# Gated decayed multi-head attention followed by a routed mixture-of-experts block

A Trainium2 kernel in raw Bass, and a series of changes to it. Each change is traced through the code, then its result is given.

The kernel walks 16 sequences of 256 tokens, and within each one eight quads of four heads, as a software pipeline in which each compute engine runs its own `step(b, q)`. The `sp` queue loads weights, decay tables and tokens; `act` and `dve` split the weights into high and low fp16 parts; `pe` projects and attends; `act` applies the activations; `dve` applies decay and gating and does the routing arithmetic; `pool` accumulates the squares for the norm. After the sequences, expert pairs are streamed through a ring of eight buffers, rows are gathered and scatter-added by indirect DMA, and a final normalisation writes `out`. Tensors passed between engines are ordered by explicit semaphores; in the sequences most awaited values are computed from `b`, `q` and the running quad index. The first sequence is unrolled in Python, sequences 1 to 15 run in a hardware loop, and a last unrolled pass drains the pipeline.

## The inputs

The reference program's inputs, by name, type and shape:

~~~text
L0_attn_hidden_states: float32 [16, 256, 256]
L0_attn_qkv_w: float32 [6144, 256]
L0_attn_out_w: float32 [256, 2048]
L0_attn_gate_w: float32 [2048, 256]
L0_attn_norm_w: float32 [2048]
L0_ffn_gate_w: float32 [256, 64]
L0_ffn_bias: float32 [64]
L0_ffn_w_gate: float32 [64, 256, 96]
L0_ffn_w_up: float32 [64, 256, 96]
L0_ffn_w_down: float32 [64, 96, 256]
L0_ffn_ws_gate: float32 [256, 96]
L0_ffn_ws_up: float32 [256, 96]
L0_ffn_ws_down: float32 [96, 256]
~~~

## The kernel

This version passes the check below. Parts that the changes do not touch are left out, as marked.

~~~python
import concourse.bass as bass
from concourse import mybir
from contextlib import ExitStack
F32 = mybir.dt.float32
F16 = mybir.dt.float16
U32 = mybir.dt.uint32
ALU = mybir.AluOpType
ACT = mybir.ActivationFunctionType
P = 128
SEQS, T, HID = 16, 256, 256
TOK = SEQS * T
HEADS, HD = 32, 64
INNER = HEADS * HD
QH = 4
NQ = HEADS // QH
STEPS = SEQS * NQ
NT = T // P
NC = HID // P
QW, GW, OW = NC * 3 * 256, NC * 256, 2 * HID
PREP = QW + GW + OW
W_SCALE = 1024.0
EPS = 1e-5
EXP, TOPK, GROUPS, TOPG, FF = 64, 6, 8, 4, 96
CAP = 2 * ((2 * 128) * TOPK // EXP)
ROUTE_SCALE = 2.5
PAIRS = EXP // 2
ROW = HID + EXP
BANDS = 112
BAND = 64
NEG = -1e30
FAR = 8192.0
RING = 8
AHEAD = 6
OUTBUF = 4
PAIR_W = 2 * 2 * NC * FF + 2 * HID
FIN = 2
FINALS = TOK // P // FIN
FACT = 4
SH = 256
LN1_LINKS, ROUTE_LINKS, FIND_LINKS = 3, 14, 5
PARTS = 4
PART = NC * 256
EARLY = 3
def parts_split(quad, part):
    steps = PARTS + 1 if quad < EARLY else 2
    before = quad * (PARTS + 1) if quad < EARLY else EARLY * (PARTS + 1) + (quad - EARLY) * 2
    return before + (part + 1 if quad < EARLY else (1 if part < PARTS else steps))
def split_ranges(quad):
    return [(i * PART, (i + 1) * PART) for i in range(PARTS)] if quad < EARLY else [(0, PARTS * PART)]
def wait(eng, sem, value):
    if not (isinstance(value, int) and value <= 0):
        eng.wait_ge(sem, value)
def wait_apart(eng, passed, *waits):
    for sem, v in waits:
        wait(eng, sem, v)
    eng.sem_inc(passed, 1)
class Chain:
    def __init__(self, eng, sem, before, passed=None):
        self.eng, self.sem, self.before, self.n, self.passed = eng, sem, before, 0, passed
    def link(self, instruction):
        self.n += 1
        instruction.then_inc(self.sem, 1)
        if self.passed is None:
            self.eng.wait_ge(self.sem, self.before + self.n)
        else:
            wait_apart(self.eng, self.passed, (self.sem, self.before + self.n))
def block_kernel(nc, x, xT, wprep, normw, decay, eye, tri, w_router, bias2, w_shared, w_shared_down,
                 w_experts, w_down, slot_consts, out):
    grows = nc.dram_tensor("gather_rows", (TOK, ROW), F32, kind="Internal").ap()
    sums = nc.dram_tensor("sums", (2 * TOK + P, HID), F32, kind="Internal").ap()
# ... lines 71 to 74 left out
    with ExitStack() as ctx:
        def sb(name, shape, dt=F32):
            return ctx.enter_context(nc.sbuf_tensor(f"sb_{name}", shape, dt))
        def sem(name):
            return ctx.enter_context(nc.semaphore(name))
        W = sb("W", [P, 2 * NQ * (QW + GW)], F16)
# ... lines 81 to 83 left out
        D = sb("D", [P, NQ, QH * T])
# ... lines 85 to 96 left out
        gt = [sb(f"gt{i}", [P, 2 * T]) for i in range(2)]
        S = sb("S", [P, QH, T + P])
        y32 = sb("y32", [P, 2 * T])
        yh = sb("yh", [P, 2 * T], F16)
        yl = sb("yl", [P, 2 * T], F16)
        sq = sb("sq", [P, 2 * T])
        acc = sb("acc", [P, 2 * T])
        o32 = sb("o32", [P, NT, HID])
        z = sb("z", [P, NT, HID])
        ssv = sb("ssv", [P, NT])
        rstd1 = sb("rstd1", [P, NT])
        mhalf = sb("mhalf", [P, FIN])
        st6 = sb("st6", [P, 2, FIN, 6])
# ... lines 110 to 163 left out
        def carve(parts, bufs, n):
            at.append(at[-1] + bufs * n)
            return flat[0:parts, at[-2]:at[-1]].rearrange("p (s n) -> p s n", s=bufs)
# ... lines 167 to 179 left out
        CHUNK = FIN * HID
# ... lines 181 to 190 left out
        pQ, pK, pV, pG, pS0, pS1, pC, pO = [
            ctx.enter_context(nc.psum_tensor(n, [P, 512], F32))
# ... lines 193 to 196 left out
        s_init = sem("s_init")
        s_tri = sem("s_tri")
        s_nwin, s_nw = sem("s_nwin"), sem("s_nw")
        s_mhalf = sem("s_mhalf")
        s_part = [sem(f"s_part{i}") for i in range(PARTS)]
        s_stage = [sem(f"s_stage{i}") for i in range(2)]
        s_decay = [sem(f"s_decay{i}") for i in range(NQ)]
        s_wh, s_wl = sem("s_wh"), sem("s_wl")
        s_xin = sem("s_xin")
        s_xh = sem("s_xh")
        s_x = sem("s_x")
        s_xn = sem("s_xn")
        s_q, s_k, s_v, s_g = sem("s_q"), sem("s_k"), sem("s_v"), sem("s_g")
# ... lines 210 to 213 left out
        s_S = sem("s_S")
        s_Sm = sem("s_Sm")
        s_C = sem("s_C")
        s_y = sem("s_y")
        s_yh, s_yl = sem("s_yh"), sem("s_yl")
        s_sq = sem("s_sq")
        s_acc = sem("s_acc")
        s_D = sem("s_D")
        s_oe = sem("s_oe")
        s_ss, s_sse = sem("s_ss"), sem("s_sse")
        s_rstd1 = sem("s_rstd1")
        s_ln1 = sem("s_ln1")
        s_z = sem("s_z")
# ... lines 227 to 252 left out
        HALF = [(0, 64), (64, 128)]
        def has(g):
            return not isinstance(g, int) or 0 <= g < STEPS
        def sequences(eng, step):
            for q in range(NQ):
                step(0, q)
            with eng.Fori(1, SEQS) as b:
                for q in range(NQ):
                    step(b, q)
            for q in range(NQ):
                step(SEQS, q)
        def behind(b):
            return not (isinstance(b, int) and b == 0)
        @block.sync
        def _(sp):
            def load_weights(Q):
                if Q >= 2:
                    sp.wait_ge(s_wl, parts_split(Q - 2, PARTS))
                sp.dma_start(stage[:, Q % 2, :], wprep[Q]).then_inc(s_stage[Q % 2], 16)
            def load_decays(Q):
                sp.dma_start(D[:, Q, :], decay[Q]).then_inc(s_decay[Q], 16)
            sp.dma_start(xs[:, :].rearrange("p (c n) -> p c n", c=NC), xT_t[0]).then_inc(s_xin, 16)
            for i in range(PARTS):
                sp.dma_start(stage[:, 0, i * PART:(i + 1) * PART], wprep[0][:, i * PART:(i + 1) * PART]).then_inc(s_part[i], 16)
            sp.dma_start(nw[:, :], normw).then_inc(s_nwin, 16)
            sp.dma_start(stage[:, 0, PARTS * PART:PREP], wprep[0][:, PARTS * PART:PREP]).then_inc(s_stage[0], 16)
            load_weights(1)
            load_decays(0)
            load_weights(2)
            load_decays(1)
            small = [(ident[:, :], eye), (triu32[:, :], tri), (wr[:, :, :], w_router), (b2[:, :, :], bias2),
                     (wsh[:, :, :], w_shared), (wsd[:, :], w_shared_down), (slotc[:, :], slot_consts)]
            sp.wait_ge(s_x, 1)
            sp.dma_start(xs[:, :].rearrange("p (c n) -> p c n", c=NC), xT_t[1]).then_inc(s_xin, 16)
            load_decays(2)
            for Q in range(3, NQ):
# ... lines 289 to 291 left out
                sp.dma_start(dst, src).then_inc(s_const, 16)
            sp.wait_ge(s_init, 1)
            for i in range(2):
                sp.dma_start(sums[TOK * i:TOK * (i + 1), :].rearrange("(p k) n -> p (k n)", p=P).rearrange("p (r m) -> p r m", m=HID),
                             zeros[:, :].unsqueeze(1).broadcast_to([P, TOK // P, HID])).then_inc(s_zero, 16)
            sp.dma_start(sums[2 * TOK:2 * TOK + P, :], zeros[:, :]).then_inc(s_rows, 16)
            def load_tokens(b):
                sp.wait_ge(s_z, b)
                sp.dma_start(xn[:, :, :], x_t[bass.ds(b - 1, 1)].rearrange("o p t n -> (o p) t n")).then_inc(s_xn, 16)
            def store_rows(b):
                sp.wait_ge(s_w, b)
                sp.dma_start(rows_t[bass.ds(b - 1, 1)].rearrange("o p t n -> (o p) t n"), xr[:, :, :]).then_inc(s_rows, 16)
            with sp.Fori(1, SEQS) as b:
                sp.wait_ge(s_x, b + 1)
                ahead = (b + 1) % SEQS
                sp.dma_start(xs[:, :].rearrange("p (c n) -> p c n", c=NC),
                             xT_t[bass.ds(ahead, 1)].rearrange("o p c n -> (o p) c n")).then_inc(s_xin, 16)
                load_tokens(b)
                store_rows(b)
            load_tokens(SEQS)
            def load_pair(p, r):
                one = bass.ds(p, 1)
                sp.dma_start(ring[r][:, 0:4 * NC * FF], w_experts[one].rearrange("o p n -> (o p) n")).then_inc(s_ring[r], 16)
                sp.dma_start(ring[r][0:FF, 4 * NC * FF:PAIR_W], w_down[one].rearrange("o p n -> (o p) n")).then_inc(s_ring[r], 16)
            def load_tile(j, r):
                sp.dma_start(x1s[:, r, :], tiles[bass.ds(j, 1)].rearrange("o p n -> (o p) n")).then_inc(s_tile[r], 16)
            sp.wait_ge(s_g, STEPS)
            for r in range(in_d, RING):
                load_pair(r, r)
            sp.wait_ge(s_rows, 16 * SEQS)
            for r in range(RING):
                load_tile(r, r)
            sp.wait_ge(s_Sm, 2 * STEPS)
            for r in range(in_d):
                load_pair(r, r)
            store_rows(SEQS)
            sp.wait_ge(s_rows, 16 * (SEQS + 1))
            with sp.Fori(0, PAIRS // RING - 1) as i:
                for r in range(RING):
                    before = RING * i + r
                    sp.wait_ge(s_md, before + 1)
                    load_pair(before + RING, r)
                    sp.wait_ge(s_sho, before + 1)
                    load_tile(before + RING, r)
            parts = [a.rearrange("(c k p) n -> c p k n", p=P, k=FIN) for a in (sums[0:TOK, :], sums[TOK:2 * TOK, :], out)]
# ... lines 337 to 346 left out
        def _(pe):
            def group(dst, terms, **kw):
                for i, (a, m) in enumerate(terms):
                    last = nc.tensor.matmul(dst, a, m, start=(i == 0), stop=(i == len(terms) - 1), **kw)
                return last
            PASSES = [(0, 0), (1, 0), (0, 1)]
            def tokens(b, part, c, t0, n):
                at = (b % 2) * (NC * T) + (c * T + t0)
                return (xh, xl)[part][:, bass.ds(at, n)]
            def weights(part, q, col, n):
                return Wv[:, part, q, col:col + n]
            def transposed(b, q, bank, cols):
                for u in range(2):
                    last = group(bank[:, u * T:(u + 1) * T],
                                 [(weights(w, q, cols(c) + u * P, P), tokens(b, t, c, 0, T))
                                  for c in range(NC) for w, t in PASSES])
                return last
            def weights_split(b, q, part):
                if isinstance(b, int) and b == 0:
                    pe.wait_ge(s_wl, parts_split(q, part))
            def project_q(b, q, g):
                weights_split(b, q, 0)
                if q == 0:
                    pe.wait_ge(s_x, b + 1)
                wait(pe, s_qe, g)
                transposed(b, q, pQ, lambda c: c * 256).then_inc(s_q, 1)
            def project_k(b, q, g):
                weights_split(b, q, 1)
                wait(pe, s_ke, g)
                transposed(b, q, pK, lambda c: PART + c * 256).then_inc(s_k, 1)
            def project_v(b, q, g):
                weights_split(b, q, 2)
                wait(pe, s_ve, g)
                for t in range(NT):
                    last = group(pV[:, t * T:(t + 1) * T],
                                 [(tokens(b, tk, c, t * P, P), weights(w, q, 2 * PART + c * 256, QH * HD))
                                  for c in range(NC) for w, tk in PASSES])
                last.then_inc(s_v, 1)
            def project_gate(b, q, g):
                weights_split(b, q, 3)
                wait(pe, s_ge, g)
                transposed(b, q, pG, lambda c: 3 * PART + c * 256).then_inc(s_g, 1)
            def scores(q, h, u):
                if u == 0:
                    pe.wait_ge(s_q2, h + 1)
                    pe.wait_ge(s_k2, h + 1)
                    wait(pe, s_Sm, 2 * h)
                else:
                    pe.wait_ge(s_Sm, 2 * h + 1)
# ... lines 396 to 402 left out
            def attention(q, h):
                pe.wait_ge(s_Sm, 2 * h + 2)
                pe.wait_ge(s_ve, h + 1)
                wait(pe, s_sq, h)
                i = q % 2
                for u in range(2):
# ... lines 409 to 416 left out
            def output(b, q, h):
                pe.wait_ge(s_yl, h + 1)
                if q == 0:
                    wait(pe, s_oe, b)
                for u in range(2):
                    for t in range(NT):
# ... lines 423 to 428 left out
            def piece(b, q, h):
                if q in (1, 2, 3, 5):
                    wait(pe, s_sq, h)
                if q == 1:
                    pe.wait_ge(s_acc, 8 * b)
                    for t in range(NT):
                        last = group(pC[:, t:t + 1], [(acc[:, u * T + t * P:u * T + (t + 1) * P], ones[:, 0:1]) for u in range(2)])
                    last.then_inc(s_ss, 1)
                if q == 2:
                    pe.wait_ge(s_x1, b)
                    for t in range(NT):
                        for c in range(NC):
                            last = nc.tensor.transpose(pC[:, c * T + t * P:c * T + (t + 1) * P],
                                                       xr[:, t, c * P:(c + 1) * P], ident[:, :])
                    last.then_inc(s_T, 1)
                if q == 3:
                    pe.wait_ge(s_x1T, b)
                    for t in range(NT):
                        last = group(pC[:, t * EXP:(t + 1) * EXP],
                                     [(x1T[:, c, t * P:(t + 1) * P], wr[:, c, :]) for c in range(NC)])
                    last.then_inc(s_r, 1)
                if q == 5:
                    pe.wait_ge(s_mask, b)
                    nc.tensor.matmul(pC[0:EXP, 0:T], mask[:, 0, :], triu[:, 0:T], start=True, stop=False)
                    nc.tensor.matmul(pC[0:EXP, P:T], mask[:, 1, :], triu[:, 0:P], start=False, stop=True).then_inc(s_cum, 1)
            def bank_of_attention(b, q):
                done = {2: s_sse, 3: s_x1T, 4: s_th, 6: s_cume}.get(q)
                if behind(b) and done is not None:
                    pe.wait_ge(done, b)
            def step(b, q):
                g = b * NQ + q
                if isinstance(b, int) and b == 0 and q == NQ - 1:
                    pe.wait_ge(s_const, 16 * 7)
                    pe.wait_ge(s_tri, 1)
                if isinstance(b, int) and b == SEQS and q >= 2:
                    piece(b, q, STEPS)
                    return
                if has(g):
                    project_q(b, q, g)
                    project_k(b, q, g)
                if has(g - 2):
                    bank_of_attention(b, q)
                    attention((q - 2) % NQ, g - 2)
                if has(g):
                    project_v(b, q, g)
                    project_gate(b, q, g)
                if has(g - 1):
                    scores((q - 1) % NQ, g - 1, 0)
                if has(g - 2):
                    output(b, (q - 2) % NQ, g - 2)
                if has(g - 1):
                    scores((q - 1) % NQ, g - 1, 1)
                if behind(b):
                    piece(b, q, g - 1)
# ... lines 483 to 487 left out
            def transpose_tokens(p, r):
                pe.wait_ge(s_tile[r], 16 * (p // RING + 1) if isinstance(p, int) else p * 2 + (16 - 2 * r))
                pe.wait_ge(s_gath[r], 16 * (p // RING + 1) if isinstance(p, int) else p * 2 + (16 - 2 * r))
                wait(pe, s_xgT, p - 1)
                for c in range(NC):
                    nc.tensor.transpose(pT[r % 2][:, SH + c * P:SH + (c + 1) * P], x1s[:, r, c * P:(c + 1) * P], ident[:, :])
                for c in range(NC):
                    last = nc.tensor.transpose(pT[r % 2][:, c * P:c * P + BANDS], xg[:, r, c * P:(c + 1) * P],
                                               ident[0:BANDS, 0:BANDS])
                last.then_inc(s_mT, 1)
# ... lines 498 to 509 left out
            def transpose_inner(p, r):
                pe.wait_ge(s_mh, p + 1)
                wait(pe, s_mhT, p - 1)
                nc.tensor.transpose(pHT[r % 2][0:FF, 0:BANDS], mh[:, r % 2, :], ident[0:BANDS, 0:BANDS]).then_inc(s_mht, 1)
            def down(p, r):
                pe.wait_ge(s_mhT, p + 1)
                wait(pe, s_sho, p - 1)
                nc.tensor.matmul(pDn[r % 2][:, SH:SH + HID], sh[:, r % OUTBUF, :], wsd[:, :], start=True, stop=True)
                for e in range(2):
                    last = nc.tensor.matmul(pDn[r % 2][BAND * e:BAND * e + CAP, 0:HID], mhT[:, r % 2, BAND * e:BAND * e + CAP],
                                            ring_d[r][:, e, :], start=True, stop=True)
                last.then_inc(s_md, 1)
# ... lines 522 to 544 left out
        def _(act):
            def split_weights(Q, parts=range(PARTS + 1)):
                i = Q % 2
                if Q > 0 and 0 in parts:
                    act.wait_ge(s_stage[i], 16 * (Q // 2 + 1))
                for n, (a, z_) in enumerate(split_ranges(Q)):
                    if n not in parts:
                        continue
                    if Q == 0:
                        act.wait_ge(s_part[n], 16)
                    nc.scalar.activation(Wv[:, 0, Q, a:z_], stage[:, i, a:z_], ACT.Copy, scale=W_SCALE).then_inc(s_wh, 1)
                if PARTS not in parts:
                    return
                if Q == 0:
                    act.wait_ge(s_stage[i], 16)
                    act.wait_ge(s_nw, 1)
                for u in range(2):
                    a = QW + GW + u * HID
                    last = nc.scalar.activation(Wo[:, 0, Q, u * HID:(u + 1) * HID], stage[:, i, a:a + HID],
                                                ACT.Copy, scale=nw[:, 2 * Q + u:2 * Q + u + 1])
                last.then_inc(s_wh, 1)
            def act_q(q, g):
                act.wait_ge(s_q, g + 1)
                wait(act, s_q2, g)
                wait(act, s_S, 2 * (g - 1))
                nc.scalar.activation(q32[:, :, :], pQ[:, :].rearrange("p (u n) -> p u n", u=2), ACT.Silu, scale=1 / W_SCALE)
                for e, (a, z_) in enumerate(HALF):
                    src = pQ[a:z_, :].rearrange("p (u n) -> p u n", u=2)
                    for lo, hi in HALF:
                        last = nc.scalar.activation(q2h[q % 2][lo:hi, :, e, :], src, ACT.Silu, scale=1 / W_SCALE)
                last.then_inc(s_qe, 1)
            def act_k(q, g):
                act.wait_ge(s_k, g + 1)
                wait(act, s_k2, g)
                a, b_ = [pK[lo:hi, :].rearrange("p (u n) -> p u n", u=2) for lo, hi in HALF]
                nc.scalar.activation(k32[:, :, :], pK[:, :].rearrange("p (u n) -> p u n", u=2), ACT.Silu, scale=1 / W_SCALE)
                nc.scalar.activation(k2[q % 2][0:64, :, 0, :], a, ACT.Silu, scale=1 / W_SCALE)
                nc.scalar.activation(k2[q % 2][0:64, :, 1, :], b_, ACT.Silu, scale=1 / W_SCALE)
                nc.scalar.activation(khB[64:128, :, :], b_, ACT.Silu, scale=1 / W_SCALE).then_inc(s_ke, 1)
            def act_v(q, g):
                act.wait_ge(s_v, g + 1)
                wait(act, s_C, g - 1)
                nc.scalar.activation(v32[q % 2][:, :, :].rearrange("p t n -> p (t n)"), pV[:, :], ACT.Silu,
                                     scale=1 / W_SCALE).then_inc(s_ve, 1)
            def act_gate(q, g):
                act.wait_ge(s_g, g + 1)
                wait(act, s_y, g - 1)
                nc.scalar.activation(gt[q % 2][:, :], pG[:, :], ACT.Tanh, scale=0.5 / W_SCALE).then_inc(s_ge, 1)
            def act_y(h):
                act.wait_ge(s_y, h + 1)
                wait(act, s_D, h)
                nc.scalar.activation(yh[:, :], y32[:, :], ACT.Copy).then_inc(s_yh, 1)
                wait(act, s_acc, h)
                nc.scalar.activation(sq[:, :], pC[:, :], ACT.Square).then_inc(s_sq, 1)
            def piece(b, q):
                if q == 3:
                    act.wait_ge(s_T, b)
                    nc.scalar.activation(x1T[:, :, :].rearrange("p c n -> p (c n)"), pC[:, :], ACT.Copy).then_inc(s_x1T, 1)
                if q == 4:
                    act.wait_ge(s_r, b)
                    nc.scalar.activation(th[:, :, :].rearrange("p t n -> p (t n)"), pC[:, 0:NT * EXP], ACT.Tanh,
                                         scale=0.5).then_inc(s_th, 1)
            def step(b, q):
                g = b * NQ + q
                if behind(b):
                    piece(b, q)
                early = isinstance(b, int) and b == 0 and q + 1 < EARLY
                if isinstance(b, int) and b == 0 and EARLY <= q + 1 < NQ:
                    split_weights(q + 1)
                if has(g):
                    act_q(q, g)
                if early:
                    split_weights(q + 1, (0, 1))
                if has(g - 2):
                    act_y(g - 2)
                if has(g):
                    act_k(q, g)
                    if early:
                        split_weights(q + 1, (2,))
                    act_v(q, g)
                    if early:
                        split_weights(q + 1, (3, PARTS))
                    act_gate(q, g)
            act.wait_ge(s_xin, 16)
            nc.scalar.activation(xh[:, 0:NC * T], xs[:, :], ACT.Copy).then_inc(s_xh, 1)
            split_weights(0)
            sequences(act, step)
            def evacuate(p, r):
                act.wait_ge(s_mT, p + 1)
                wait(act, s_mgu, p - 1)
                bank = pT[r % 2][:, :].rearrange("p (s c n) -> p s c n", s=2, c=NC)
                nc.scalar.activation(xgT[:, r % 2, :, :], bank[:, 0, :, 0:BANDS], ACT.Copy)
                nc.scalar.activation(sxT[:, r % 2, :, :], bank[:, 1, :, :], ACT.Copy).then_inc(s_xgT, 1)
            def pairs(i):
                for r in range(RING):
                    p = RING * i + r
                    if not (isinstance(p, int) and p == PAIRS - 1):
                        evacuate(p + 1, (r + 1) % RING)
                    act.wait_ge(s_mgu, p + 1)
                    wait(act, s_mh, p - 1)
                    nc.scalar.activation(mhs[:, r % 2, :], pH[r % 2][0:BANDS, 0:FF], ACT.Silu)
                    nc.scalar.activation(shs[:, r % 2, :], pH[r % 2][0:FF, SH:SH + P], ACT.Silu).then_inc(s_mhs, 1)
                    if not (isinstance(p, int) and p < 1):
                        evacuate_inner(p - 1, (r - 1) % RING)
            def evacuate_inner(p, r):
                act.wait_ge(s_mht, p + 1)
                wait(act, s_md, p - 1)
                nc.scalar.activation(mhT[:, r % 2, :], pHT[r % 2][0:FF, 0:BANDS], ACT.Copy).then_inc(s_mhT, 1)
            evacuate(0, 0)
# ... lines 654 to 658 left out
            for c in range(FINALS):
                act.wait_ge(s_nm, c + 1)
                for k in range(FIN):
                    last = nc.scalar.activation(fo[c][:, k, :], f0[c][:, k, :], ACT.Identity,
# ... lines 663 to 665 left out
        def _(dve):
            def split_weights(Q, parts=range(PARTS + 1)):
                i = Q % 2
                for n, (a, z_) in enumerate(split_ranges(Q)):
                    if n not in parts:
                        continue
                    dve.wait_ge(s_wh, parts_split(Q, n))
                    nc.vector.scalar_tensor_tensor(Wv[:, 1, Q, a:z_], stage[:, i, a:z_], W_SCALE, Wv[:, 0, Q, a:z_],
                                                   ALU.mult, ALU.subtract).then_inc(s_wl, 1)
                if PARTS not in parts:
                    return
                dve.wait_ge(s_wh, parts_split(Q, PARTS))
                for u in range(2):
                    a = QW + GW + u * HID
                    cols = slice(u * HID, (u + 1) * HID)
                    last = nc.vector.scalar_tensor_tensor(Wo[:, 1, Q, cols], stage[:, i, a:a + HID],
                                                          nw[:, 2 * Q + u:2 * Q + u + 1], Wo[:, 0, Q, cols],
                                                          ALU.mult, ALU.subtract)
                last.then_inc(s_wl, 1)
            def gate(q, h):
                dve.wait_ge(s_C, h + 1)
                dve.wait_ge(s_ge, h + 1)
                nc.vector.scalar_tensor_tensor(y32[:, :], gt[q % 2][:, :], 1.0, pC[:, :], ALU.add, ALU.mult).then_inc(s_y, 1)
            def low_y(h):
                dve.wait_ge(s_yh, h + 1)
                nc.vector.tensor_tensor(yl[:, :], y32[:, :], yh[:, :], ALU.subtract).then_inc(s_yl, 1)
            def low_q(q, g):
                dve.wait_ge(s_qe, g + 1)
                h, l = q2h[q % 2], q2l[q % 2]
                nc.vector.tensor_tensor(l[0:64, :, 0, :], q32[0:64, :, :], h[0:64, :, 0, :], ALU.subtract)
                nc.vector.tensor_tensor(l[64:128, :, 1, :], q32[64:128, :, :], h[64:128, :, 1, :], ALU.subtract).then_inc(s_ql, 1)
                dve.wait_ge(s_ql, g + 1)
                nc.vector.tensor_copy(l[64:128, :, 0, :], l[0:64, :, 0, :])
                nc.vector.tensor_copy(l[0:64, :, 1, :], l[64:128, :, 1, :]).then_inc(s_q2, 1)
            def low_k(q, g):
                dve.wait_ge(s_ke, g + 1)
                k = k2[q % 2]
                nc.vector.tensor_tensor(k[64:128, :, 0, :], k32[0:64, :, :], k[0:64, :, 0, :], ALU.subtract)
                nc.vector.tensor_tensor(k[64:128, :, 1, :], k32[64:128, :, :], khB[64:128, :, :], ALU.subtract).then_inc(s_k2, 1)
            def decayed(b, q, h, u):
                dve.wait_ge(s_S, 2 * h + u + 1)
                if isinstance(b, int) and u == 0 and b == 0:
                    dve.wait_ge(s_decay[q], 16)
                d = D[:, q, :].rearrange("p (h n) -> p h n", h=QH)[:, 2 * u:2 * u + 2, :]
                nc.vector.tensor_tensor(S[:, 2 * u:2 * u + 2, 0:T], pS0[:, :].rearrange("p (h n) -> p h n", h=2), d, ALU.mult)
                nc.vector.tensor_tensor(S[:, 2 * u:2 * u + 2, T:T + P], pS1[:, 0:2 * P].rearrange("p (h n) -> p h n", h=2),
                                        d[:, :, 0:P], ALU.mult).then_inc(s_Sm, 1)
            def norm_sums(b):
                f = (2 * W_SCALE) ** 2
                dve.wait_ge(s_ss, b)
                nc.vector.tensor_scalar(ssv[:, :], pC[:, 0:NT], f / INNER, f * EPS, ALU.mult, ALU.add).then_inc(s_sse, 1)
            def residual(b):
                chain = Chain(dve, s_ln1, LN1_LINKS * (b - 1), s_dve_passed)
# ... lines 719 to 735 left out
            def normed(b):
                dve.wait_ge(s_rstd2, b)
                dve.wait_ge(s_rows, 16 * b)
                for t in range(NT):
                    last = nc.vector.tensor_scalar(xr[:, t, 0:HID], z[:, t, :], mv[:, t, 0:1], rstd2[:, t:t + 1],
                                                   ALU.subtract, ALU.mult)
                last.then_inc(s_x1, 1)
# ... lines 743 to 777 left out
            def route_weights(b):
                chain = route["chain"]
                dve.wait_ge(s_mask, b)
                for t in range(NT):
                    last = nc.vector.scalar_tensor_tensor(wsel[:, t, :], mask[:, t, :], 1.0, sc[:, t, :], ALU.mult, ALU.mult,
                                                          accum_out=wsum[:, t:t + 1])
                chain.link(last)
                chain.link(nc.vector.reciprocal(wrec[:, :], wsum[:, :]))
                for t in range(NT):
                    last = nc.vector.tensor_scalar(xr[:, t, HID:ROW], wsel[:, t, :], wrec[:, t:t + 1], ROUTE_SCALE,
                                                   ALU.mult, ALU.mult)
                last.then_inc(s_w, 1)
                assert chain.n == ROUTE_LINKS, chain.n
            def evacuate_output(b):
                dve.wait_ge(s_D, 8 * b)
                nc.vector.tensor_copy(o32[:, :, :].rearrange("p t n -> p (t n)"), pO[:, :]).then_inc(s_oe, 1)
            def running_counts(b):
                dve.wait_ge(s_cum, b)
                nc.vector.tensor_scalar(cumb[:, 0:T], pC[0:EXP, 0:T], carry[:, 0:1], None, ALU.add).then_inc(s_cume, 1)
            def search(b):
                wait_apart(dve, s_dve_passed, (s_cume, b))
                for k in range(0, CAP, 8):
                    nc.vector.max_index(found[:, k:k + 8], vals[:, k:k + 8], cumb[:, :])
            def fill_slots(b):
                chain = Chain(dve, s_find, FIND_LINKS * (b - 1), s_dve_passed)
                chain.link(nc.vector.tensor_copy(carry[:, :], cumb[:, T - 1:T]))
                chain.link(nc.vector.tensor_copy(foundf[:, :], found[:, :]))
                chain.link(nc.vector.tensor_scalar(pen[:, :], foundf[:, :], float(T), FAR, ALU.is_ge, ALU.mult))
                chain.link(nc.vector.scalar_tensor_tensor(cand[:, :], foundf[:, :], first[:, 0:1], pen[:, :], ALU.add, ALU.add))
                nc.vector.tensor_tensor(ids[:, 0:CAP], ids[:, 0:CAP], cand[:, :], ALU.min)
                chain.link(nc.vector.tensor_scalar(first[:, :], first[:, :], float(T), None, ALU.add))
                assert chain.n == FIND_LINKS, chain.n
            def step(b, q):
                g = b * NQ + q
                if isinstance(b, int) and b == 0 and q == NQ - 1:
                    dve.wait_ge(s_const, 16 * 7)
                    nc.vector.tensor_copy(triu[:, :], triu32[:, :]).then_inc(s_tri, 1)
                    dve.wait_ge(s_mhalf, 2)
                    nc.vector.tensor_copy(cumb[:, T:T + CAP], vals[:, :])
                if behind(b):
                    if q == 2:
                        norm_sums(b)
                        evacuate_output(b)
                        residual(b)
                    if q == 4:
                        route_scores(b)
                    if q == 5:
                        route_groups(b)
                        route_experts(b)
                    if q == 6:
                        running_counts(b)
                        search(b)
                    if q == 7:
                        fill_slots(b)
                        route_weights(b)
                early = isinstance(b, int) and b == 0 and q + 1 < EARLY
                if isinstance(b, int) and b == 0 and EARLY <= q + 1 < NQ:
                    split_weights(q + 1)
                if has(g - 2):
                    gate((q - 2) % NQ, g - 2)
                if has(g - 1) and early:
                    decayed(b, (q - 1) % NQ, g - 1, 0)
                if has(g):
                    low_q(q, g)
                if early:
                    split_weights(q + 1, (0, 1))
                if has(g - 2):
                    low_y(g - 2)
                if behind(b) and q == 2:
                    normed(b)
                if has(g - 1) and not early:
                    decayed(b, (q - 1) % NQ, g - 1, 0)
                if early:
                    split_weights(q + 1, (2,))
                if has(g):
                    low_k(q, g)
                if has(g - 1):
                    decayed(b, (q - 1) % NQ, g - 1, 1)
                if early:
                    split_weights(q + 1, (3, PARTS))
                if isinstance(b, int) and b == 0 and q == NQ - 1:
                    dve.wait_ge(s_decay[q], 16)
                if isinstance(b, int) and b == SEQS and q == 1:
                    nc.vector.memset(wo, 0.0)
            nc.vector.memset(zeros[:, :], 0.0).then_inc(s_init, 1)
            nc.vector.memset(z[:, :, :], 0.0).then_inc(s_z, 1)
            for a, value in ((ones[:, :], 1.0), (gs[:, :, :], NEG), (carry[:, :], 0.0), (first[:, :], 0.0),
                             (ids[:, :], 4 * FAR)):
                nc.vector.memset(a, value)
            dve.wait_ge(s_xh, 1)
            nc.vector.tensor_tensor(xl[:, 0:NC * T], xs[:, :], xh[:, 0:NC * T], ALU.subtract).then_inc(s_x, 1)
            dve.wait_ge(s_nwin, 16)
            nc.vector.tensor_scalar(nw[:, :], nw[:, :], W_SCALE, None, ALU.mult).then_inc(s_nw, 1)
            split_weights(0)
            sequences(dve, step)
            chain = Chain(dve, s_slots, 0)
            nc.vector.scalar_tensor_tensor(idss[:, :], ids[:, :], region, dummy, ALU.add, ALU.min)
            chain.link(nc.vector.tensor_scalar(idsg[:, :], ids[:, :], float(TOK - 1), None, ALU.min))
            for dst, src in ((bandg, idsg), (bands, idss)):
                for e, (a, z_) in enumerate(((0, BAND), (BAND, BANDS))):
# ... lines 878 to 883 left out
            def gather_column(p, r):
                nc.vector.tensor_copy(gcol[:, r:r + 1], gidx[:, bass.ds(p, 1)]).then_inc(s_gcol, 1)
            def weigh(p, r):
                dve.wait_ge(s_md, p + 1)
                wait(dve, s_sc, 16 * (p + 1 - OUTBUF))
                for e in range(2):
                    a = BAND * e
# ... lines 891 to 893 left out
                nc.vector.tensor_tensor(shared[:, bass.ds(p, 1), :].rearrange("p o n -> p (o n)"), pDn[r % 2][:, SH:SH + HID],
                                        x1s[:, r, :], ALU.add).then_inc(s_sho, 1)
            def pairs(i):
                for r in range(RING):
                    p = RING * i + r
                    dve.wait_ge(s_mhs, p + 1)
                    wait(dve, s_mht, p - 1)
                    wait(dve, s_md, p + 1 - OUTBUF)
                    nc.vector.tensor_tensor(sh[:, r % OUTBUF, :], shs[:, r % 2, :], pH[r % 2][0:FF, SH + P:SH + 2 * P], ALU.mult)
                    nc.vector.tensor_tensor(mh[:, r % 2, :], mhs[:, r % 2, :], pH[r % 2][0:BANDS, FF:2 * FF],
# ... lines 904 to 917 left out
            for c in range(FINALS + 2):
                if c < FINALS:
                    dve.wait_ge(s_fl[c], 32)
                    nc.vector.tensor_tensor(f0[c], f0[c], f1[c], ALU.add).then_inc(s_fadd, 1)
                if 1 <= c <= FINALS:
                    i = c - 1
# ... lines 924 to 929 left out
                if c < FINALS:
                    dve.wait_ge(s_fadd, 2 * c + 1)
                    nc.vector.tensor_tensor(f0[c], f0[c], fo[c], ALU.add).then_inc(s_fadd, 1)
                if 1 <= c <= FINALS:
                    dve.wait_ge(s_fag, c)
                    if c >= 2:
                        dve.wait_ge(s_frs, c - 1)
                    nc.vector.tensor_scalar(vv[:, :], fmv[:, (c - 1) % FACT, :, 1], EPS, None, ALU.add).then_inc(s_fv, 1)
                if c >= 2:
                    i = (c - 2) % FACT
# ... lines 940 to 948 left out
        def _(pool):
            def split_tokens(b):
                at = (b % 2) * (NC * T)
                waits = [(s_xin, 16 * (b + 1))]
                if not (isinstance(b, int) and b < 2):
                    waits.append((s_g, NQ * (b - 1)))
                wait_apart(pool, s_pool_passed, *waits)
                nc.gpsimd.tensor_copy(xh[:, bass.ds(at, NC * T)], xs[:, :]).then_inc(s_xh, 1)
                pool.wait_ge(s_xh, b + 1)
                nc.gpsimd.tensor_tensor(xl[:, bass.ds(at, NC * T)], xs[:, :], xh[:, bass.ds(at, NC * T)], ALU.subtract).then_inc(s_x, 1)
            def add_squares(b, q, h):
                if q == 0:
                    wait_apart(pool, s_pool_passed, (s_sq, h + 1), (s_ss, b))
                    nc.gpsimd.tensor_copy(acc[:, :], sq[:, :]).then_inc(s_acc, 1)
                else:
                    pool.wait_ge(s_sq, h + 1)
                    pool.wait_ge(s_acc, h)
                    nc.gpsimd.tensor_tensor(acc[:, :], acc[:, :], sq[:, :], ALU.add).then_inc(s_acc, 1)
            def step(b, q):
                g = b * NQ + q
                last_b = isinstance(b, int) and b == SEQS
                if behind(b) and q == 2:
                    pool.wait_ge(s_sse, b)
                    nc.gpsimd.tensor_tensor(rstd1[:, :], ssv[:, :], mhalf[:, 0:NT], ALU.pow).then_inc(s_rstd1, 1)
                    pool.wait_ge(s_var, b)
                    nc.gpsimd.tensor_tensor(rstd2[:, 0:NT], vv[:, 0:NT], mhalf[:, 0:NT], ALU.pow).then_inc(s_rstd2, 1)
                if has(g - 2):
                    add_squares(b, (q - 2) % NQ, g - 2)
                if q == 3 and not last_b:
                    split_tokens(b + 1)
            nc.gpsimd.memset(mhalf[:, :], -0.5).then_inc(s_mhalf, 1)
            nc.gpsimd.iota(vals[:, :], [[1, CAP]], base=1, channel_multiplier=0, allow_small_or_imprecise_dtypes=True).then_inc(s_mhalf, 1)
            sequences(pool, step)
            def gather(p, r):
                wait_apart(pool, s_pool_passed, (s_gcol, p + 1), (s_wo, p + 1 - RING))
                nc.gpsimd.indirect_dma_start(xg[:, r, :], None, grows[:, :],
                                             bass.IndirectOffsetOnAxis(ap=gcol[:, r:r + 1], axis=0)).then_inc(s_gath[r], 16)
            def pairs(i):
                for r in range(RING):
                    p = RING * i + r
                    if not (isinstance(p, int) and p + AHEAD >= PAIRS):
                        gather(p + AHEAD, (r + AHEAD) % RING)
                    wait_apart(pool, s_pool_passed, (s_wo, p + 1), (s_sc, 16 * p))
                    nc.gpsimd.indirect_dma_start(sums[:, :], bass.IndirectOffsetOnAxis(ap=scol[:, r:r + 1], axis=0),
                                                 wo[:, r % OUTBUF, :], None, compute_op=ALU.add).then_inc(s_sc, 16)
            pool.wait_ge(s_rows, 16 * (SEQS + 1))
            for p in range(AHEAD):
                gather(p, p)
            pool.wait_ge(s_zero, 32)
            pairs(0)
            with pool.Fori(1, PAIRS // RING - 1) as i:
                pairs(i)
            pairs(PAIRS // RING - 1)
            for c in range(FINALS):
                pool.wait_ge(s_fv, c + 1)
                nc.gpsimd.tensor_tensor(frs[:, c % FACT, :], vv[:, :], mhalf[:, :], ALU.pow).then_inc(s_frs, 1)
def kernel(**inputs):
    import numpy as np
# ... lines 1007 to 1043 left out
    aps = {k: nc.dram_tensor(k, v.shape, mybir.dt.from_np(v.dtype), kind="ExternalInput").ap() for k, v in arrays.items()}
    out = nc.dram_tensor("out", (TOK, HID), F32, kind="ExternalOutput").ap()
# ... lines 1046 to 1049 left out
~~~

## The check

Each version is built for the chip and then run in the instruction-level simulator with its race detector on. The run must end, and the outputs must be finite and agree with the reference within bounds. A version can fail by a data race (a PSUM bank conflict among them), a semaphore race, a deadlock, NaN or inf, wrong values, a read of memory that it has not written, or a refusal by the build. The simulator fills memory that was never written with NaN and refuses most reads of bytes that still belong to an earlier tile.

## Change 1, to the kernel above

~~~diff
--- before.py
+++ after.py
@@ -200,7 +200,7 @@
         s_mhalf = sem("s_mhalf")
         s_part = [sem(f"s_part{i}") for i in range(PARTS)]
         s_stage = [sem(f"s_stage{i}") for i in range(2)]
-        s_decay = [sem(f"s_decay{i}") for i in range(NQ)]
+        s_decay = [sem(f"s_decay{i}") for i in range(2)]
         s_wh, s_wl = sem("s_wh"), sem("s_wl")
         s_xin = sem("s_xin")
         s_xh = sem("s_xh")
@@ -270,7 +270,7 @@
                     sp.wait_ge(s_wl, parts_split(Q - 2, PARTS))
                 sp.dma_start(stage[:, Q % 2, :], wprep[Q]).then_inc(s_stage[Q % 2], 16)
             def load_decays(Q):
-                sp.dma_start(D[:, Q, :], decay[Q]).then_inc(s_decay[Q], 16)
+                sp.dma_start(D[:, Q, :], decay[Q]).then_inc(s_decay[Q % 2], 16)
             sp.dma_start(xs[:, :].rearrange("p (c n) -> p c n", c=NC), xT_t[0]).then_inc(s_xin, 16)
             for i in range(PARTS):
                 sp.dma_start(stage[:, 0, i * PART:(i + 1) * PART], wprep[0][:, i * PART:(i + 1) * PART]).then_inc(s_part[i], 16)
@@ -705,7 +705,7 @@
             def decayed(b, q, h, u):
                 dve.wait_ge(s_S, 2 * h + u + 1)
                 if isinstance(b, int) and u == 0 and b == 0:
-                    dve.wait_ge(s_decay[q], 16)
+                    dve.wait_ge(s_decay[q % 2], 16 * (q // 2 + 1))
                 d = D[:, q, :].rearrange("p (h n) -> p h n", h=QH)[:, 2 * u:2 * u + 2, :]
                 nc.vector.tensor_tensor(S[:, 2 * u:2 * u + 2, 0:T], pS0[:, :].rearrange("p (h n) -> p h n", h=2), d, ALU.mult)
                 nc.vector.tensor_tensor(S[:, 2 * u:2 * u + 2, T:T + P], pS1[:, 0:2 * P].rearrange("p (h n) -> p h n", h=2),
@@ -856,7 +856,7 @@
                 if early:
                     split_weights(q + 1, (3, PARTS))
                 if isinstance(b, int) and b == 0 and q == NQ - 1:
-                    dve.wait_ge(s_decay[q], 16)
+                    dve.wait_ge(s_decay[q % 2], 16 * (q // 2 + 1))
                 if isinstance(b, int) and b == SEQS and q == 1:
                     nc.vector.memset(wo, 0.0)
             nc.vector.memset(zeros[:, :], 0.0).then_inc(s_init, 1)
~~~

The eight per-quad `s_decay` semaphores become two, chosen by the parity of the quad, and both `dve` waits now count multiples of 16. Two things are to be checked: whether `s_decay[q % 2]` reaching `16 * (q // 2 + 1)` proves that `D[:, q, :]` has landed when `load_decays(q + 2)` may be in flight, and whether the waits before the loop cover every `D` slice read inside it.

On `sp` the order is `load_decays(0)`, `load_weights(2)`, `load_decays(1)`, the wait for `s_x`, the `xs` load and `load_decays(2)`. The only waits between the two even loads are `s_wl` at 5 and `s_x` at 1, and `dve` raises both before `sequences(dve, step)`. In step 1, ahead of `low_q`, `dve` waits for `s_decay[0]` at 16. Its splits up to there cover quads 0 and 1, whose loads were issued before `load_decays(0)`.

Both decay loads can therefore be in flight at that wait. The Trainium skill's page "DMA: Bandwidth & Descriptors" says that each engine posts its own +1, and that a later load can fill an earlier load's count. Eight engines that finish both loads make 16 while the other eight still owe their parts of `D[:, 0, :]`.

Before the loop, quads 6 and 7 await 64 on their semaphores, the sum of four loads of 16, so every slice read inside it is covered. The ambiguous wait is quad 0's, which either load can meet: a semaphore race.

Verdict: it fails with a semaphore race.

Result: the version failed with a semaphore race.

~~~text
SemaphoreRace: DVE (I-3730) waits for semaphore $114 s_decay0 >= 16, which can be met by SP (I-60) (incremented it to 16) and also by SP (I-66) (incremented it to 32): on hardware the wait may pass after either.
~~~

## Change 2, to the kernel above

~~~diff
--- before.py
+++ after.py
@@ -200,7 +200,7 @@
         s_mhalf = sem("s_mhalf")
         s_part = [sem(f"s_part{i}") for i in range(PARTS)]
         s_stage = [sem(f"s_stage{i}") for i in range(2)]
-        s_decay = [sem(f"s_decay{i}") for i in range(NQ)]
+        s_decay = [sem(f"s_decay{i}") for i in range(2)]
         s_wh, s_wl = sem("s_wh"), sem("s_wl")
         s_xin = sem("s_xin")
         s_xh = sem("s_xh")
@@ -270,7 +270,7 @@
                     sp.wait_ge(s_wl, parts_split(Q - 2, PARTS))
                 sp.dma_start(stage[:, Q % 2, :], wprep[Q]).then_inc(s_stage[Q % 2], 16)
             def load_decays(Q):
-                sp.dma_start(D[:, Q, :], decay[Q]).then_inc(s_decay[Q], 16)
+                sp.dma_start(D[:, Q, :], decay[Q]).then_inc(s_decay[Q % 2], 16)
             sp.dma_start(xs[:, :].rearrange("p (c n) -> p c n", c=NC), xT_t[0]).then_inc(s_xin, 16)
             for i in range(PARTS):
                 sp.dma_start(stage[:, 0, i * PART:(i + 1) * PART], wprep[0][:, i * PART:(i + 1) * PART]).then_inc(s_part[i], 16)
@@ -295,20 +295,18 @@
                 sp.dma_start(sums[TOK * i:TOK * (i + 1), :].rearrange("(p k) n -> p (k n)", p=P).rearrange("p (r m) -> p r m", m=HID),
                              zeros[:, :].unsqueeze(1).broadcast_to([P, TOK // P, HID])).then_inc(s_zero, 16)
             sp.dma_start(sums[2 * TOK:2 * TOK + P, :], zeros[:, :]).then_inc(s_rows, 16)
-            def load_tokens(b):
+            def sequence(b):
+                if not (isinstance(b, int) and b == SEQS):
+                    sp.wait_ge(s_x, b + 1)
+                    ahead = (b + 1) % SEQS
+                    sp.dma_start(xs[:, :].rearrange("p (c n) -> p c n", c=NC),
+                                 xT_t[bass.ds(ahead, 1)].rearrange("o p c n -> (o p) c n")).then_inc(s_xin, 16)
                 sp.wait_ge(s_z, b)
                 sp.dma_start(xn[:, :, :], x_t[bass.ds(b - 1, 1)].rearrange("o p t n -> (o p) t n")).then_inc(s_xn, 16)
-            def store_rows(b):
                 sp.wait_ge(s_w, b)
                 sp.dma_start(rows_t[bass.ds(b - 1, 1)].rearrange("o p t n -> (o p) t n"), xr[:, :, :]).then_inc(s_rows, 16)
             with sp.Fori(1, SEQS) as b:
-                sp.wait_ge(s_x, b + 1)
-                ahead = (b + 1) % SEQS
-                sp.dma_start(xs[:, :].rearrange("p (c n) -> p c n", c=NC),
-                             xT_t[bass.ds(ahead, 1)].rearrange("o p c n -> (o p) c n")).then_inc(s_xin, 16)
-                load_tokens(b)
-                store_rows(b)
-            load_tokens(SEQS)
+                sequence(b)
             def load_pair(p, r):
                 one = bass.ds(p, 1)
                 sp.dma_start(ring[r][:, 0:4 * NC * FF], w_experts[one].rearrange("o p n -> (o p) n")).then_inc(s_ring[r], 16)
@@ -324,7 +322,7 @@
             sp.wait_ge(s_Sm, 2 * STEPS)
             for r in range(in_d):
                 load_pair(r, r)
-            store_rows(SEQS)
+            sequence(SEQS)
             sp.wait_ge(s_rows, 16 * (SEQS + 1))
             with sp.Fori(0, PAIRS // RING - 1) as i:
                 for r in range(RING):
@@ -705,7 +703,7 @@
             def decayed(b, q, h, u):
                 dve.wait_ge(s_S, 2 * h + u + 1)
                 if isinstance(b, int) and u == 0 and b == 0:
-                    dve.wait_ge(s_decay[q], 16)
+                    dve.wait_ge(s_decay[q % 2], 16 * (q // 2 + 1))
                 d = D[:, q, :].rearrange("p (h n) -> p h n", h=QH)[:, 2 * u:2 * u + 2, :]
                 nc.vector.tensor_tensor(S[:, 2 * u:2 * u + 2, 0:T], pS0[:, :].rearrange("p (h n) -> p h n", h=2), d, ALU.mult)
                 nc.vector.tensor_tensor(S[:, 2 * u:2 * u + 2, T:T + P], pS1[:, 0:2 * P].rearrange("p (h n) -> p h n", h=2),
@@ -835,8 +833,6 @@
                     split_weights(q + 1)
                 if has(g - 2):
                     gate((q - 2) % NQ, g - 2)
-                if has(g - 1) and early:
-                    decayed(b, (q - 1) % NQ, g - 1, 0)
                 if has(g):
                     low_q(q, g)
                 if early:
@@ -845,7 +841,7 @@
                     low_y(g - 2)
                 if behind(b) and q == 2:
                     normed(b)
-                if has(g - 1) and not early:
+                if has(g - 1):
                     decayed(b, (q - 1) % NQ, g - 1, 0)
                 if early:
                     split_weights(q + 1, (2,))
@@ -856,7 +852,7 @@
                 if early:
                     split_weights(q + 1, (3, PARTS))
                 if isinstance(b, int) and b == 0 and q == NQ - 1:
-                    dve.wait_ge(s_decay[q], 16)
+                    dve.wait_ge(s_decay[q % 2], 16 * (q // 2 + 1))
                 if isinstance(b, int) and b == SEQS and q == 1:
                     nc.vector.memset(wo, 0.0)
             nc.vector.memset(zeros[:, :], 0.0).then_inc(s_init, 1)
~~~

Decay loads share two semaphores by parity, the last `xn` load moves behind the wait for `s_Sm`, and early `decayed` calls follow `low_q`. Two things are to be checked: whether a count on `s_decay[q % 2]` proves that `D[:, q, :]` has landed, and whether `s_Sm` reaches `2 * STEPS` without `dve` needing the `xn` load that `sequence(SEQS)` now issues afterwards.

On `sp`, `load_weights(2)` is issued after `load_decays(0)`. The wait for `s_decay[0]` at 16 now follows `split_weights(2, (0, 1))`, which awaits `s_wh` at 11. `act` raises that only after `s_stage[0]` reaches 32, all of `load_weights(2)`. Both copies span 128 partitions on 16 engines, and the Trainium skill's page "DMA: Bandwidth & Descriptors" says an engine's semaphore write lands after all its earlier writes. `D[:, 0, :]` has landed by then, even with `load_decays(2)` in flight.

In steps 2 to 6 the leading `split_weights(q + 1)` proves `D[:, q - 1, :]` likewise, since `sp` takes quads in rising order. Quads 6 and 7 await 64, the sum of four loads.

`2 * STEPS` is 256, given by `decayed` for h = 127 in `dve`'s step (SEQS, 0). That step calls `gate`, `low_y` and `decayed`, none reading `xn`; `residual(SEQS)` comes at q = 2. `s_rows` reaches 256 from one store plus 15 trips. `sequence(SEQS)` issues the `xn` load before awaiting `s_w`, so no circle closes.

Verdict: it passes the check.

Result: the version passed the check.

## Change 3, to the kernel above

~~~diff
--- before.py
+++ after.py
@@ -41,12 +41,12 @@
 PARTS = 4
 PART = NC * 256
 EARLY = 3
+def split_ranges(quad):
+    n = PARTS if quad < EARLY else 2
+    return [(i * (PARTS * PART // n), (i + 1) * (PARTS * PART // n)) for i in range(n)]
 def parts_split(quad, part):
-    steps = PARTS + 1 if quad < EARLY else 2
-    before = quad * (PARTS + 1) if quad < EARLY else EARLY * (PARTS + 1) + (quad - EARLY) * 2
-    return before + (part + 1 if quad < EARLY else (1 if part < PARTS else steps))
-def split_ranges(quad):
-    return [(i * PART, (i + 1) * PART) for i in range(PARTS)] if quad < EARLY else [(0, PARTS * PART)]
+    before = sum(len(split_ranges(i)) + 1 for i in range(quad))
+    return before + part * len(split_ranges(quad)) // PARTS + 1
 def wait(eng, sem, value):
     if not (isinstance(value, int) and value <= 0):
         eng.wait_ge(sem, value)
@@ -100,7 +100,8 @@
         yh = sb("yh", [P, 2 * T], F16)
         yl = sb("yl", [P, 2 * T], F16)
         sq = sb("sq", [P, 2 * T])
-        acc = sb("acc", [P, 2 * T])
+        fold = sb("fold", [P, T])
+        acc = sb("acc", [P, T])
         o32 = sb("o32", [P, NT, HID])
         z = sb("z", [P, NT, HID])
         ssv = sb("ssv", [P, NT])
@@ -217,7 +218,7 @@
         s_y = sem("s_y")
         s_yh, s_yl = sem("s_yh"), sem("s_yl")
         s_sq = sem("s_sq")
-        s_acc = sem("s_acc")
+        s_fold, s_acc = sem("s_fold"), sem("s_acc")
         s_D = sem("s_D")
         s_oe = sem("s_oe")
         s_ss, s_sse = sem("s_ss"), sem("s_sse")
@@ -432,7 +433,7 @@
                 if q == 1:
                     pe.wait_ge(s_acc, 8 * b)
                     for t in range(NT):
-                        last = group(pC[:, t:t + 1], [(acc[:, u * T + t * P:u * T + (t + 1) * P], ones[:, 0:1]) for u in range(2)])
+                        last = group(pC[:, t:t + 1], [(acc[:, t * P:(t + 1) * P], ones[:, 0:1])])
                     last.then_inc(s_ss, 1)
                 if q == 2:
                     pe.wait_ge(s_x1, b)
@@ -594,7 +595,7 @@
                 act.wait_ge(s_y, h + 1)
                 wait(act, s_D, h)
                 nc.scalar.activation(yh[:, :], y32[:, :], ACT.Copy).then_inc(s_yh, 1)
-                wait(act, s_acc, h)
+                wait(act, s_fold, h)
                 nc.scalar.activation(sq[:, :], pC[:, :], ACT.Square).then_inc(s_sq, 1)
             def piece(b, q):
                 if q == 3:
@@ -669,7 +670,7 @@
                 for n, (a, z_) in enumerate(split_ranges(Q)):
                     if n not in parts:
                         continue
-                    dve.wait_ge(s_wh, parts_split(Q, n))
+                    dve.wait_ge(s_wh, parts_split(Q, 0) + n)
                     nc.vector.scalar_tensor_tensor(Wv[:, 1, Q, a:z_], stage[:, i, a:z_], W_SCALE, Wv[:, 0, Q, a:z_],
                                                    ALU.mult, ALU.subtract).then_inc(s_wl, 1)
                 if PARTS not in parts:
@@ -831,8 +832,7 @@
                         fill_slots(b)
                         route_weights(b)
                 early = isinstance(b, int) and b == 0 and q + 1 < EARLY
-                if isinstance(b, int) and b == 0 and EARLY <= q + 1 < NQ:
-                    split_weights(q + 1)
+                later = isinstance(b, int) and b == 0 and EARLY <= q + 1 < NQ
                 if has(g - 2):
                     gate((q - 2) % NQ, g - 2)
                 if has(g - 1) and early:
@@ -845,6 +845,8 @@
                     low_y(g - 2)
                 if behind(b) and q == 2:
                     normed(b)
+                if later:
+                    split_weights(q + 1, (0,))
                 if has(g - 1) and not early:
                     decayed(b, (q - 1) % NQ, g - 1, 0)
                 if early:
@@ -855,6 +857,8 @@
                     decayed(b, (q - 1) % NQ, g - 1, 1)
                 if early:
                     split_weights(q + 1, (3, PARTS))
+                if later:
+                    split_weights(q + 1, (1, PARTS))
                 if isinstance(b, int) and b == 0 and q == NQ - 1:
                     dve.wait_ge(s_decay[q], 16)
                 if isinstance(b, int) and b == SEQS and q == 1:
@@ -866,9 +870,10 @@
                 nc.vector.memset(a, value)
             dve.wait_ge(s_xh, 1)
             nc.vector.tensor_tensor(xl[:, 0:NC * T], xs[:, :], xh[:, 0:NC * T], ALU.subtract).then_inc(s_x, 1)
+            split_weights(0, range(PARTS))
             dve.wait_ge(s_nwin, 16)
             nc.vector.tensor_scalar(nw[:, :], nw[:, :], W_SCALE, None, ALU.mult).then_inc(s_nw, 1)
-            split_weights(0)
+            split_weights(0, (PARTS,))
             sequences(dve, step)
             chain = Chain(dve, s_slots, 0)
             nc.vector.scalar_tensor_tensor(idss[:, :], ids[:, :], region, dummy, ALU.add, ALU.min)
@@ -957,13 +962,15 @@
                 pool.wait_ge(s_xh, b + 1)
                 nc.gpsimd.tensor_tensor(xl[:, bass.ds(at, NC * T)], xs[:, :], xh[:, bass.ds(at, NC * T)], ALU.subtract).then_inc(s_x, 1)
             def add_squares(b, q, h):
+                pool.wait_ge(s_sq, h + 1)
+                wait(pool, s_acc, h)
+                nc.gpsimd.tensor_tensor(fold[:, :], sq[:, 0:T], sq[:, T:2 * T], ALU.add).then_inc(s_fold, 1)
                 if q == 0:
-                    wait_apart(pool, s_pool_passed, (s_sq, h + 1), (s_ss, b))
-                    nc.gpsimd.tensor_copy(acc[:, :], sq[:, :]).then_inc(s_acc, 1)
+                    wait_apart(pool, s_pool_passed, (s_fold, h + 1), (s_ss, b))
+                    nc.gpsimd.tensor_copy(acc[:, :], fold[:, :]).then_inc(s_acc, 1)
                 else:
-                    pool.wait_ge(s_sq, h + 1)
-                    pool.wait_ge(s_acc, h)
-                    nc.gpsimd.tensor_tensor(acc[:, :], acc[:, :], sq[:, :], ALU.add).then_inc(s_acc, 1)
+                    pool.wait_ge(s_fold, h + 1)
+                    nc.gpsimd.tensor_tensor(acc[:, :], acc[:, :], fold[:, :], ALU.add).then_inc(s_acc, 1)
             def step(b, q):
                 g = b * NQ + q
                 last_b = isinstance(b, int) and b == SEQS
~~~

Later quads split weights in two halves, `sq` is folded into `fold` before accumulation into a narrower `acc`, and `dve` splits are reordered. Two things are to be checked: whether each `parts_split` count implies that the `Wv` columns its waiter reads are written, and whether `s_fold`, `s_acc` and `s_ss` order every reuse of `sq`, `fold` and `acc` after its last reader.

Quads 0 to 2 keep four ranges of 512 columns; later quads get (0, 1024), holding Q and K, and (1024, 2048), holding V and the gate. There `part * len(split_ranges(quad)) // PARTS + 1` gives 1, 1, 2, 2 for parts 0 to 3 and 3 for `PARTS`. `act` and `dve` raise three counts per later quad in that order, and `dve` awaits `parts_split(Q, 0) + n`, the matching range. `dve` splits quad q + 1 within its step q, and `pe`, projecting that quad in step q + 1, awaits the count of the range that it reads. For quad 0, `act` needs `s_nw` only for `Wo`, so splitting four ranges before `nw` closes no circle.

`fold` is rewritten after `s_acc` at h, when the previous accumulation has read it. `act` rewrites `sq` after `s_fold` at h, when the previous fold has read it. `acc` is restarted after `s_ss` at b, raised by the matmuls that read it, and they awaited `s_acc` at 8 * b. Each accumulation awaits `s_fold` at h + 1. `fold` already adds both halves of `sq`, so one matmul per token tile keeps the sum.

Verdict: it passes the check.

Result: the version passed the check.
